# A change to a kernel

A Trainium2 kernel in raw Bass. Each change is traced through the code before it is run; then its result is given, and at the end why.

## The inputs

The reference program's inputs, by name, type and shape:

~~~text
L0_attn_hidden_states: float32 [2, 2048, 256]
L0_attn_Wq: float32 [256, 256]
L0_attn_bq: float32 [256]
L0_attn_Wqa: float32 [256, 16]
L0_attn_bqa: float32 [16]
L0_attn_Wk: float32 [256, 256]
L0_attn_bk: float32 [256]
L0_attn_Wka: float32 [256, 16]
L0_attn_bka: float32 [16]
L0_attn_Wt: float32 [256, 256]
L0_attn_bt: float32 [256]
L0_ffn_norm_weight: float32 [256]
L0_ffn_router_w: float32 [8, 256]
L0_ffn_sw1: float32 [256, 1024]
L0_ffn_sb1: float32 [1024]
L0_ffn_sw2: float32 [1024, 256]
L0_ffn_sb2: float32 [256]
L0_ffn_ew1: float32 [8, 256, 1024]
L0_ffn_eb1: float32 [8, 1024]
L0_ffn_ew2: float32 [8, 1024, 256]
L0_ffn_eb2: float32 [8, 256]
~~~

## The kernel

This version passes the check below. Parts that the changes do not touch are left out, as marked.

~~~python
from contextlib import ExitStack
import numpy as np
import concourse.bass as bass
from concourse import mybir
ALU = mybir.AluOpType
ACT = mybir.ActivationFunctionType
F32 = mybir.dt.float32
F32R = mybir.dt.float32r
BF16 = mybir.dt.bfloat16
I32 = mybir.dt.int32
U32 = mybir.dt.uint32
X = mybir.AxisListType.X
# ... lines 13 to 17 left out
B, S = 2, 2048
T = B * S
NT = T // P
# ... lines 21 to 24 left out
ROWS = {"S": 4, "A": 4, "B": 2, "C": 1}
PATTERN = "BACABBACABACABBACABACACABAC"
NA, NBT, NCT = (PATTERN.count(k) for k in "ABC")
SLOTS = NA + NBT + NCT
# ... lines 29 to 31 left out
SA = 5
SZ = SH - SA
# ... lines 34 to 48 left out
C_CUM = C_RHO + SLOTS * E
# ... lines 50 to 65 left out
def build(nc, x, consts, attn, norm, bt, wpack, b1pack, b2pack, out):
    with ExitStack() as ctx:
# ... lines 68 to 75 left out
        x_sb = sb("x_sb", [P, NT, D])
# ... lines 77 to 101 left out
        slots = sb("slots", [P, SLOTS + 2 * NBT + 4 * NCT])
        eid = sb("eid", [P, SLOTS], I32)
# ... lines 104 to 130 left out
        bcmp = flat[:, 0:(SLOTS + NBT + 2 * NCT) * E].rearrange("p (n e) -> p n e", e=E)
# ... lines 132 to 177 left out
        bk_ = spare[:, 1, 896:1024].rearrange("p (b k h) -> p b k h", b=B, k=KD)
        crow, chi = xin[0:2, 0, 0, 0:D], xin[0:2, 0, 1, 0:D]
        lgT = flat[:, 0:1024].rearrange("p (r n) -> p r n", r=2)
        x_rows = x.rearrange("b (t p) d -> p (b t) d", p=P)
        out_rows = out.rearrange("b (t p) d -> p (b t) d", p=P)
        zs_rows = zs.rearrange("(n p) d -> p n d", p=P)
        ys_rows = ys.rearrange("(k n p) d -> k p n d", k=2, p=P)
        lanes = cst[:, C_LANE:C_LANE + P].rearrange("p (o j) -> p o j", o=1)
        tiles = cst[:, C_TILE:C_TILE + NP].rearrange("p (n o) -> p n o", o=1)
        C_POOL, C_HEAD = 0, D
        C_FOLD, C_SB, C_SUM, C_MAX = 0, 2 * P, 2 * P, 3 * P
        def wide(ap, n):
            return ap.rearrange("p (o n) -> p o n", o=1).to_broadcast([ap.shape[0], P // n, n])
        first_loaded = [sem(f"first_loaded{t}") for t in range(2 * CH)]
        x_loaded = [sem(f"x_loaded{c}") for c in range(NC)]
        cst_loaded, table_loaded, att_loaded, fold_loaded = sem("cst_loaded"), sem("table_loaded"), sem("att_loaded"), sem("fold_loaded")
        nw_loaded, bt_loaded, rw_ready = sem("nw_loaded"), sem("bt_loaded"), sem("rw_ready")
        raw_loaded = [sem("raw_loaded0"), sem("raw_loaded1")]
        b_loaded = [sem("b_loaded0"), sem("b_loaded1")]
        w_hi = [sem("w1_hi"), sem("w2_hi")]
        w_lo = [sem("w1_lo"), sem("w2_lo")]
        xhi_ready, xlo_ready = sem("xhi_ready"), sem("xlo_ready")
        hhi_ready, hlo_ready, rank_read = sem("hhi_ready"), sem("hlo_ready"), sem("rank_read")
        xin_loaded = [sem("xin_loaded0"), sem("xin_loaded1")]
        z_stored = [sem(f"z_stored{i}") for i in range(4)]
        unit_hot_ready, lane_hot_ready, value_hot_ready = sem("unit_hot_ready"), sem("lane_hot_ready"), sem("value_hot_ready")
        found_ps = sem("found_ps")
        y_stored = [sem(f"y_stored{r}") for r in range(4)]
        idx_ready = sem("idx_ready")
        bias_loaded = sem("bias_loaded")
        half_added, bias_added = sem("half_added"), sem("bias_added")
        dve_step, pool_step = sem("dve_step"), sem("pool_step")
        var_ready, rstd_ready, fill_ready = sem("var_ready"), sem("rstd_ready"), sem("fill_ready")
        nmr_ready, xn_even, xn_odd = sem("nmr_ready"), sem("xn_even"), sem("xn_odd")
        xnT_ps, xnT_ready = sem("xnT_ps"), sem("xnT_ready")
        fold_ps, aq_ready = sem("fold_ps"), sem("aq_ready")
        def by_batch(name):
            return [sem(f"{name}{b}") for b in range(B)]
        score_ps, rowmax_ready, rowmaxT_ps = by_batch("score_ps"), by_batch("rowmax_ready"), by_batch("rowmaxT_ps")
        headmax_ready, max_ps, bias_ready = by_batch("headmax_ready"), by_batch("max_ps"), by_batch("bias_ready")
        prob_ready, probT_ps, probT_ready = by_batch("prob_ready"), by_batch("probT_ps"), by_batch("probT_ready")
        pooled_ps, rsum_ready, pooled_div = by_batch("pooled_ps"), by_batch("rsum_ready"), by_batch("pooled_div")
        pooledT_ps, pooled_sb, headed_ps = by_batch("pooledT_ps"), by_batch("pooled_sb"), by_batch("headed_ps")
        gk_ready, key_ps, key_ready = by_batch("gk_ready"), by_batch("key_ps"), by_batch("key_ready")
        mix_ready, m_ps, m_ready, crow_ready = by_batch("mix_ready"), by_batch("m_ps"), by_batch("m_ready"), by_batch("crow_ready")
        proj_ps, x1_ready = sem("proj_ps"), sem("x1_ready")
        var2_ready, zscale_ready = sem("var2_ready"), sem("zscale_ready")
        z_even, z_odd, zT_ps, zT_ready = sem("z_even"), sem("z_odd"), sem("zT_ps"), sem("zT_ready")
        nmr2_ready = sem("nmr2_ready")
        logits_sb, lgT_ps = sem("logits_sb"), sem("lgT_ps")
        logits_ps, el_ready, onehot_ready = sem("logits_ps"), sem("el_ready"), sem("onehot_ready")
        rank_ps, routed = sem("rank_ps"), sem("routed")
        up_ps, hid_ready, down_done, out_done = sem("up_ps"), sem("hid_ready"), sem("down_done"), sem("out_done")
        blkT_ps = sem("blkT_ps")
        combined_half = sem("combined_half")
        token_rows = [sem(f"token_rows{r}") for r in range(RING)]
        combined, out_stored = sem("combined"), sem("out_stored")
        kinds = "S" * SA + PATTERN + "S" * SZ
        NG = len(kinds)
        nrow = [ROWS[k] for k in kinds]
        steps = [4 if k == "C" else 2 * ROWS[k] for k in kinds]
        G0 = [sum(steps[:g]) for g in range(NG + 1)]
        L0 = [sum(2 * r for r in nrow[:g]) for g in range(NG + 1)]
        lows_before = [L0[g] + max(0, j - 2 if kinds[g] == "C" else j) for g in range(NG) for j in range(steps[g])]
        Q0 = [sum(nrow[:g]) for g in range(NG + 1)]
        use = [min(max(g - SA + 1, 0), SLOTS + 1) for g in range(NG)]
        nth = [kinds[:g].count(kinds[g]) for g in range(NG)]
        late_w1 = [g > 0 and kinds[g - 1] + kinds[g] == "CA" for g in range(NG)]
# ... lines 246 to 252 stand in the diff
        by_act = [t for t in range(NT) if t not in by_dve]
        block = ctx.enter_context(nc.Block())
        @block.sync
        def _(sp):
            def load_x(c):
                sp.dma_start(x_sb[:, c * CH:(c + 1) * CH, :],
                             x_rows[:, c * CH:(c + 1) * CH, :]).then_inc(x_loaded[c], 16)
            for t in range(2 * CH):
                sp.dma_start(x_sb[:, t:t + 1, :], x_rows[:, t:t + 1, :]).then_inc(first_loaded[t], 16)
            load_x(2)
            sp.dma_start(cst[:, 0:C_EYE], consts[:, 0:C_EYE]).then_inc(cst_loaded, 16)
            load_x(3)
            sp.dma_start(att[:, 0:A_WQ], attn[:, 0:A_WQ]).then_inc(fold_loaded, 16)
            for c in range(4, NC):
                load_x(c)
            sp.dma_start(att[:, A_WQ:A_ALL], attn[:, A_WQ:A_ALL]).then_inc(att_loaded, 16)
            sp.dma_start(nw[:, :], norm).then_inc(nw_loaded, 16)
            sp.dma_start(cst[:, C_EYE:C_ALL], consts[:, C_EYE:C_ALL]).then_inc(table_loaded, 16)
            sp.dma_start(bt_bc[:, :], bt.to_broadcast([P, D])).then_inc(bt_loaded, 16)
            def matrix(u, h, e):
                if u >= 1:
                    sp.wait_ge(w_lo[h], u)
                src = wpack[e] if isinstance(e, int) else wpack[bass.ds(e, 1)].rearrange("a p n -> (a p) n")
                sp.dma_start(raw[:, h, :], src[:, h * W2:(h + 1) * W2]).then_inc(raw_loaded[h], 16)
            def biases(u, e):
                if isinstance(e, int):
                    one, two = b1pack[e], b2pack[e:e + 1, :]
                else:
                    one, two = b1pack[bass.ds(e, 1)].rearrange("a p n -> (a p) n"), b2pack[bass.ds(e, 1), :]
                sp.dma_start(b1[:, u % 2, :], one).then_inc(b_loaded[u % 2], 16)
                sp.dma_start(b2[:, u % 2, :], two.to_broadcast([P, D])).then_inc(b_loaded[u % 2], 16)
            matrix(0, 0, E)
            matrix(0, 1, E)
            biases(0, E)
            sp.dma_start(b2s[:, :], b2pack[E:E + 1, :].to_broadcast([P, D])).then_inc(bias_loaded, 16)
            for c in range(NC):
                sp.wait_ge(z_even, 2 * (c + 1))
                sp.wait_ge(z_odd, 2 * (c + 1))
                sp.dma_start(zs_rows[:, c * CH:(c + 1) * CH, :],
                             z_sb[:, c * CH:(c + 1) * CH, :]).then_inc(z_stored[c // 2], 16)
            def store_rows(n):
                t = 2 * n
                sp.wait_ge(combined, 2 * n + 2)
                if t >= 4 * SA:
                    sp.wait_ge(out_done, Q0[SA + SLOTS] + t - 4 * SA + 2)
                sp.dma_start(out_rows[:, t:t + 2, :], x_sb[:, t:t + 2, :]).then_inc(out_stored, 16)
            def expert_id(j):
                return sp.value_load(eid[0:1, slot_of[j]:slot_of[j] + 1], min_val=0, max_val=E - 1)
            sp.wait_ge(routed, 1)
            e = expert_id(0)
            matrix(1, 0, e)
            matrix(1, 1, e)
            biases(1, e)
            e = expert_id(1)
            matrix(2, 0, e)
            for j in range(SLOTS):
                g, u = SA + j, j + 1
                matrix(u + 1, 1, e)
                if u + 2 <= SLOTS + 1:
                    after = expert_id(j + 2) if j + 2 < SLOTS else E
                    matrix(u + 2, 0, after)
                sp.wait_ge(out_done, Q0[g])
                biases(u + 1, e)
                e = after
            for r in range(4):
                sp.wait_ge(y_stored[r], 16 * len(range(r, QX, 4)))
            sp.wait_ge(w_lo[1], SLOTS + 2)
# ... lines 320 to 330 left out
        def _(pool):
# ... lines 332 to 346 left out
            def scatter(j, q):
                n = Q0[SA + j] - Q0[SA] + q
                y = unit_of[j] + q
                pool.wait_ge(out_done, Q0[SA + j] + q + 1)
# ... lines 351 to 357 left out
            for j in range(3):
                for q in range(nrow[SA + j]):
                    gather(j, q)
            for j in range(SLOTS):
                if j + 3 < SLOTS:
                    for q in range(nrow[SA + j + 3]):
                        gather(j + 3, q)
                for q in range(nrow[SA + j]):
                    scatter(j, q)
        @block.tensor
        def _(pe):
# ... lines 369 to 503 left out
                mm(psT[:, 1, 0:NT * E], tri_hot[:, 0, :], ones_hot[:], start=True, stop=True)
                mm(psT[:, 1, NT * E:2 * NT * E], tri_hot[:, 1, :], ones_hot[:], start=True, stop=True).then_inc(rank_ps, 1)
            def turn(j):
                pe.wait_ge(xin_loaded[j % 2], 16 * rows_of_side[j])
                if j == 0:
                    pe.wait_ge(idx_ready, 1)
                for q in range(nrow[SA + j]):
                    for k in range(KD):
                        last = nc.tensor.transpose(psT[:, k, q * P:(q + 1) * P], xin[:, j % 2, q, k * P:(k + 1) * P], ident)
                last.then_inc(blkT_ps, 1)
            def find(i):
                pe.wait_ge(lane_hot_ready, i + 1)
                pe.wait_ge(value_hot_ready, i + 1)
                for n in range(PAIRS):
                    last = mm(psT[:, 0, 0:2 * CW], lane_hot[:, i % 2, n, :],
                              value_hot[i % 2][:, n].rearrange("p s c -> p (s c)"),
                              start=(i == 0 and n == 0), stop=(i == NP // PAIRS - 1 and n == PAIRS - 1))
                last.then_inc(found_ps, 1)
            def up_rows(g):
                slot = 2 * use[g] % 4
                pe.wait_ge(w_lo[0], use[g] + 1)
                pe.wait_ge(xlo_ready, g + 1)
                for j in range(2):
                    n = G0[g] + j
                    pe.wait_ge(hid_ready, n - 3)
                    acc = psU[:, n % 4, :]
                    cols = [slice(k * H + j * 512, k * H + (j + 1) * 512) for k in range(KD)]
                    for k in range(KD):
                        mm(acc, xhl[:, k, 0, 0:P], whi[slot][:, cols[k]], start=(k == 0), stop=False)
                        mm(acc, xhl[:, k, 0, 0:P], wlo[slot][:, cols[k]], start=False, stop=False)
                    for k in range(KD):
                        last = mm(acc, xhl[:, k, 1, 0:P], whi[slot][:, cols[k]], start=False, stop=(k == KD - 1))
                    last.then_inc(up_ps, 1)
            def turn_hidden(g):
                for j in range(2):
                    n = G0[g] + 2 + j
                    pe.wait_ge(hid_ready, n - 1)
                    for i in range(4):
                        last = nc.tensor.transpose(psU[:, n % 4, i * P:(i + 1) * P], hid[:, (n - 2) % 4, i * P:(i + 1) * P], ident)
                    last.then_inc(up_ps, 1)
            def up(g, slot, groups=None):
                pe.wait_ge(xhi_ready, g + 1)
                rows, per = nrow[g] * P, 4 // nrow[g]
                for j in groups or range(2 * nrow[g]):
                    n = G0[g] + j
                    if n >= 4:
                        pe.wait_ge(hid_ready, n - 3)
                    for i in range(per):
                        acc = psU[:, n % 4, i * rows:(i + 1) * rows]
                        cols = [slice(k * H + (j * per + i) * P, k * H + (j * per + i + 1) * P) for k in range(KD)]
                        for k in range(KD):
                            mm(acc, whi[slot][:, cols[k]], xhl[:, k, 0, 0:rows], start=(k == 0), stop=False)
                        for k in range(KD):
                            mm(acc, wlo[slot][:, cols[k]], xhl[:, k, 0, 0:rows], start=False, stop=False)
                        if j == 0 and i == 0:
                            pe.wait_ge(xlo_ready, g + 1)
                        for k in range(KD):
                            last = mm(acc, whi[slot][:, cols[k]], xhl[:, k, 1, 0:rows], start=False, stop=(k == KD - 1))
                    last.then_inc(up_ps, 1)
            def down(g, slot):
                rows = nrow[g] * P
                for q in range(nrow[g]):
                    n = Q0[g] + q
                    if n >= 2:
                        pe.wait_ge(out_done, n - 1)
                    acc = psD[:, n % 2, :].rearrange("p (s n) -> p s n", s=2)
                    late = kinds[g] == "S" and g > SA and q == 0
                    if q == nrow[g] - 1 and kinds[g + 1:g + 2] == "C":
# ... lines 572 to 583 stand in the diff
                        if q == 0 and c * rows % 512 == 0:
                            pe.wait_ge(hlo_ready, L0[g] + c * rows // 512 + 1)
                        part = slice(c * rows + q * P, c * rows + (q + 1) * P)
                        return mm(acc[:, 1, :], hlo[:, part], whi[slot][:, c * D:(c + 1) * D], start=False, stop=(c == MH - 1))
                    first = MH - 1 if late else 4 if kinds[g] == "C" else MH
                    early = MH - 2 if late else 4 if kinds[g] == "C" else 0
                    for c in range(first):
                        high(c)
                    if q == nrow[g] - 1 and kinds[g + 1:g + 2] == "C":
                        turn_hidden(g + 1)
                    for c in range(early):
                        rest(c)
                    for c in range(first, MH):
                        high(c)
                    for c in range(early, MH):
                        last = rest(c)
                    last.then_inc(down_done, 1)
                    if g == 0 and q == 2:
                        ranks()
                    if g == FIND:
                        find(1 + q)
                    if g == FIND + 1 and q < 2:
                        find(6 + q)
            pe.wait_ge(fill_ready, 1)
            for _ in range(18):
                mm(psU[:, 3, 0:256], flat[:, 0:P], flat[:, 0:256], start=True, stop=True)
            pe.wait_ge(cst_loaded, 16)
            for q in range(4):
                turn_rows(q)
            fold_query()
            for q in range(4, 8):
                turn_rows(q)
            score(0, 0)
            busy(psU[:, 3, 0:256], 1)
            turn_max(0, 0)
            turn_rows(8)
            spread_max(0, 0)
            turn_rows(9)
            turn_rows(10)
            turn_probs(0, 0)
            turn_rows(11)
            pool_rows(0, 0)
            busy(psU[:, 3, 0:256], 1)
            turn_pooled(0, 0)
            project_pooled(0, 0)
            turn_rows(12)
            turn_rows(13)
            fold_key(0)
            turn_rows(14)
            score(0, 1)
            turn_rows(15)
            turn_max(0, 1)
            busy(psU[:, 3, 0:256], 1)
            spread_max(0, 1)
            score(1, 0)
            turn_probs(0, 1)
            turn_max(1, 0)
            pool_rows(0, 1)
            spread_max(1, 0)
            pe.wait_ge(xnT_ready, NT // 2)
            busy(psT[:, 0, 0:256], 1)
            turn_pooled(0, 1)
            turn_probs(1, 0)
            project_pooled(0, 1)
            pool_rows(1, 0)
            mix(0)
            turn_pooled(1, 0)
            project(0)
# ... lines 652 to 708 left out
            for g in range(NG):
                u = use[g]
                if kinds[g] != "C":
                    pe.wait_ge(w_lo[0], u + 1)
                    up(g, 2 * u % 4, range(4, 8) if g == 0 else None)
                if 0 <= g + 1 - SA < SLOTS:
                    turn(g + 1 - SA)
# ... lines 716 to 722 left out
        def _(act):
# ... lines 724 to 767 left out
            def turned_hi(g):
                rows = nrow[g] * P
                if kinds[g] == "S":
                    if g:
                        act.wait_ge(up_ps, G0[g])
                    else:
                        act.wait_ge(z_stored[0], 32)
                    for k in range(KD):
                        last = nc.scalar.activation(xhl[:, k, 0, :], xT[:, nth[g], k, :], copy)
                else:
                    act.wait_ge(blkT_ps, g - SA + 1)
                    for k in range(KD):
                        last = nc.scalar.activation(xhl[:, k, 0, 0:rows], psT[:, k, 0:rows], copy, scale=nw[:, k:k + 1])
                last.then_inc(xhi_ready, 1)
            def rows_outs(first, end):
                for q in range(first, end):
                    rows_out(q)
            def z_outs(first, end):
                for q in range(first, end):
                    z_out(q)
            normalise_odd(0)
            rows_outs(0, 4)
            normalise_odd(1)
            rows_outs(4, 8)
            normalise_odd(2)
            rows_out(8)
            exponentials(0, 0)
            rows_out(9)
            probs_out(0, 0)
            rows_outs(10, 12)
            pooled_out(0, 0)
            normalise_odd(3)
            rows_outs(12, 16)
            exponentials(0, 1)
            probs_out(0, 1)
            split_hi(0, 0, 0)
            pooled_out(0, 1)
            exponentials(1, 0)
            probs_out(1, 0)
            pooled_out(1, 0)
            mix_out(0)
            split_hi(1, 0, 1)
            exponentials(1, 1)
            z_rows_odd(0)
            probs_out(1, 1)
            act.wait_ge(nw_loaded, 16)
            z_out(0)
            z_out(1)
            pooled_out(1, 1)
            z_out(2)
            mix_out(1)
            z_out(3)
            z_rows_odd(1)
            z_outs(4, 8)
            z_rows_odd(2)
            turned_hi(0)
            z_outs(8, 10)
            def evict(g, j):
                u, rows, per = use[g], nrow[g] * P, 4 // nrow[g]
                n = G0[g] + j
                act.wait_ge(up_ps, n + 1)
                if n >= 4:
                    act.wait_ge(hlo_ready, lows_before[n - 4] + 1)
                if kinds[g] == "C" and j < 2:
                    nc.scalar.activation(hid[:, n % 4, :], psU[:, n % 4, :], copy).then_inc(hid_ready, 1)
                    return
                for i in range(per):
                    m = (j - 2 if kinds[g] == "C" else j) * per + i
# ... lines 836 to 842 stand in the diff
            def hidden(g):
                act.wait_ge(b_loaded[use[g] % 2], 32 * (use[g] // 2 + 1))
                for j in range(steps[g]):
                    evict(g, j)
            act.wait_ge(b_loaded[0], 32)
            act.wait_ge(z_stored[1], 32)
            act.wait_ge(z_stored[2], 32)
            evict(0, 0)
            z_out(10)
            evict(0, 1)
            z_out(11)
            logits_out(0)
            evict(0, 2)
            z_outs(12, 14)
            evict(0, 3)
            z_outs(14, 16)
            logits_out(1)
            def row_values(i):
                act.wait_ge(unit_hot_ready, i + 1)
                nc.scalar.activation(value_hot[i % 2][:, :, 0, :], unit_hot[i % 2][:], copy,
                                     scale=cst[:, C_ROW:C_ROW + 1]).then_inc(value_hot_ready, 1)
            for r in range(2):
                act.wait_ge(lgT_ps, r + 1)
                nc.scalar.activation(
                    pr[:, r * 16:(r + 1) * 16, :].rearrange("p (g i) e -> p i g e", g=4),
                    psT[:, r, :].rearrange("p (i g e) -> p i g e", i=4, g=4)[:, :, :, 0:E],
                    ACT.Exp, scale=-1.0).then_inc(el_ready, 1)
            act.wait_ge(z_stored[3], 32)
            for j in range(4, 8):
                evict(0, j)
            for g in range(NG):
                if g:
                    hidden(g)
                if g == FIND:
                    row_values(2)
                if g + 1 < NG:
                    turned_hi(g + 1)
                if g == FIND:
                    row_values(3)
                    row_values(4)
                    row_values(5)
                if g == FIND - 1:
                    row_values(0)
                    row_values(1)
                if g == FIND + 1:
                    row_values(6)
                    row_values(7)
                    act.wait_ge(found_ps, NP // PAIRS)
                if g == 0:
                    act.wait_ge(rank_ps, 1)
                    nc.scalar.activation(posm[:], psT[:, 1, 0:NT * E].rearrange("p (t e) -> p e t", e=E), copy)
                    nc.scalar.activation(tot[:], psT[:, 1, NT * E:2 * NT * E].rearrange("p (t e) -> p e t", e=E),
                                         copy).then_inc(rank_read, 1)
                if g + 1 < NG and use[g + 1] > use[g]:
                    u = use[g + 1]
                    if g == SA - 1:
                        split_hi(0, u, 2 * u % 4)
                        act.wait_ge(xlo_ready, RING)
                    else:
                        act.wait_ge(down_done, Q0[g])
                    split_hi(1, u, (2 * u + 1) % 4)
                    if u + 1 <= SLOTS + 1 and not late_w1[g + 1]:
                        act.wait_ge(up_ps, G0[g + 1])
                        split_hi(0, u + 1, 2 * (u + 1) % 4)
        @block.vector
        def _(dve):
            count = [0]
            def link(ins):
# ... lines 911 to 1045 left out
            def turned_lo(g):
                dve.wait_ge(xhi_ready, g + 1)
                rows = nrow[g] * P
                for k in range(KD):
                    if kinds[g] == "S":
                        last = V.tensor_tensor(xhl[:, k, 1, :], xT[:, nth[g], k, :], xhl[:, k, 0, :].bitcast(F32), ALU.subtract)
                    else:
                        last = V.scalar_tensor_tensor(xhl[:, k, 1, 0:rows], psT[:, k, 0:rows], nw[:, k:k + 1],
                                                      xhl[:, k, 0, 0:rows].bitcast(F32), ALU.mult, ALU.subtract)
# ... lines 1055 to 1065 left out
            folded_query()
            first_moments(2)
            helpers()
            row_max(0, 0)
            offsets(2)
            normalise_even(16, 20)
            head_max(0, 0)
            normalise_even(20, 24)
            softmax_bias(0, 0)
            stats_of(6)
            first_moments(3)
            reciprocal_sum(0, 0)
            offsets(3)
            normalise_even(24, 28)
            add_groups(0, 0)
            normalise_even(28, 32)
            dve.wait_ge(table_loaded, 16)
            pooled_query(0)
            folded_key(0)
            row_max(0, 1)
            head_max(0, 1)
            softmax_bias(0, 1)
            row_max(1, 0)
            head_max(1, 0)
            reciprocal_sum(0, 1)
            softmax_bias(1, 0)
            add_groups(0, 1)
            pooled_key(0)
            reciprocal_sum(1, 0)
            dve.wait_ge(bt_loaded, 16)
            bias_row(0)
            add_groups(1, 0)
            first_lo(0, 0)
            pooled_query(1)
            add_rows(0)
            folded_key(1)
            add_rows(1)
            add_rows(2)
            row_max(1, 1)
            head_max(1, 1)
            second_moments(0)
            add_rows(4)
            softmax_bias(1, 1)
            z_rows_even(0)
            add_rows(5)
            add_rows(6)
            reciprocal_sum(1, 1)
            V.tensor_copy(rwT.rearrange("p k n -> p (k n)"), rw_in).then_inc(rw_ready, 1)
            first_lo(0, 1)
            add_groups(1, 1)
            pooled_key(1)
            second_moments(1)
            bias_row(1)
            z_rows_even(1)
            first_lo(1, 0)
            add_rows(8)
            add_rows(9)
            first_lo(1, 1)
            add_rows(10)
            second_moments(2)
            add_rows(12)
            z_rows_even(2)
            add_rows(13)
            add_rows(14)
            second_moments(3)
            turned_lo(0)
            z_rows_even(3)
            def low(g, j):
# ... lines 1134 to 1142 stand in the diff
                                ALU.subtract).then_inc(hlo_ready, 1)
            def lows(g, first, end):
                for j in range(first, end):
                    low(g, j)
            def hidden(g):
                if late_w1[g]:
                    low(g, 0)
                    whole_half(use[g] + 1, 0)
                    lows(g, 1, 3)
                    whole_half(use[g] + 1, 1)
                    lows(g, 3, 8)
                else:
                    lows(g, 0, 2 * nrow[g])
            def whole_half(u, n):
                half = slice(n * W2 // 2, (n + 1) * W2 // 2)
                slot = 2 * u % 4
                dve.wait_ge(raw_loaded[0], 16 * (u + 1))
                V.tensor_copy(whi[slot][:, half], raw[:, 0, half]).then_inc(w_hi[0], 1)
                half_lo(0, u, n)
            def out_rows_of(g, q):
                n, u = Q0[g] + q, use[g]
                acc = psD[:, n % 2, :].rearrange("p (s n) -> p s n", s=2)
                if kinds[g] == "S":
                    row = x_sb[:, 4 * nth[g] + q, :]
                    if g > SA:
                        dve.wait_ge(bias_added, NT)
                    dve.wait_ge(down_done, n + 1)
                    V.tensor_tensor(row, acc[:, 0, :], row, ALU.add).then_inc(half_added, 1)
                else:
                    y = n - Q0[SA]
                    row = yo[:, y % 4, :]
                    dve.wait_ge(b_loaded[u % 2], 32 * (u // 2 + 1))
                    dve.wait_ge(down_done, n + 1)
                    if y >= 4:
                        dve.wait_ge(y_stored[y % 4], 16 * (y // 4))
                    V.tensor_tensor(row, acc[:, 0, :], b2[:, u % 2, :], ALU.add).then_inc(half_added, 1)
                dve.wait_ge(half_added, n + 1)
                V.tensor_tensor(row, acc[:, 1, :], row, ALU.add).then_inc(out_done, 1)
            def half_lo(h, u, n):
                half = slice(n * W2 // 2, (n + 1) * W2 // 2)
                slot = (2 * u + h) % 4
                dve.wait_ge(w_hi[h], 2 * u + n + 1)
                last = V.tensor_tensor(wlo[slot][:, half], raw[:, h, half], whi[slot][:, half].bitcast(F32), ALU.subtract)
                if n:
                    last.then_inc(w_lo[h], 1)
            def finish(g):
                u = use[g] + 1
                fresh = g + 1 < NG and use[g + 1] == u
                ahead = fresh and u + 1 <= SLOTS + 1 and not late_w1[g + 1]
                if g + 1 < NG:
                    turned_lo(g + 1)
                if nrow[g] == 4:
                    if g == SA - 1:
                        half_lo(0, u, 0)
                        half_lo(0, u, 1)
                    out_rows_of(g, 0)
                    if fresh:
                        half_lo(1, u, 0)
                    out_rows_of(g, 1)
                    if fresh:
                        half_lo(1, u, 1)
                    out_rows_of(g, 2)
                    if ahead:
                        half_lo(0, u + 1, 0)
                        half_lo(0, u + 1, 1)
                    if kinds[g + 1] != "C":
                        out_rows_of(g, 3)
                    if kinds[g] == "A" and kinds[g + 1] != "C":
                        shared_bias(nth[g])
                else:
                    half_lo(1, u, 0)
                    half_lo(1, u, 1)
                    for q in range(nrow[g]):
# ... lines 1216 to 1219 left out
            def shared_bias(i):
                if i == 0:
                    dve.wait_ge(bias_loaded, 16)
                    dve.wait_ge(out_done, 4 * SA)
# ... lines 1224 to 1237 left out
            lows(0, 0, 4)
# ... lines 1239 to 1242 left out
            lows(0, 4, 8)
# ... lines 1244 to 1305 left out
            def experts_of_slots():
                rho = cst[:, C_RHO:C_RHO + SLOTS * E].rearrange("p (n e) -> p n e", e=E)
                first = 0
                for row, skip in ((0, 0), (1, NA), (2, NA + NBT)):
                    n = SLOTS - skip
# ... lines 1311 to 1315 left out
                four, two, one = slots[:, 0:SLOTS], slots[:, SLOTS:SLOTS + nB], slots[:, SLOTS + nB:SLOTS + nB + nC]
                more, most = slots[:, SLOTS + nB + nC:SLOTS + 2 * nB + nC], slots[:, SLOTS + 2 * nB + nC:SLOTS + 2 * nB + 2 * nC]
# ... lines 1318 to 1324 left out
                link(V.tensor_scalar(four, four, float(E - 1), None, ALU.min))
                V.tensor_copy(eid[:], four).then_inc(routed, 1)
            def lane_and_unit():
                whole = pos[:].rearrange("p k t -> p (k t)")
                units, rest = part[:, 0, :], part[:, 1, :]
                V.tensor_scalar(units, whole, 7, None, ALU.logical_shift_right)
                link(V.tensor_scalar(rest, whole, P - 1, None, ALU.bitwise_and))
                V.tensor_copy(place[:, 0, :], units)
                link(V.tensor_copy(place[:, 1, :], rest))
            def hot(i):
                pair = slice(i * PAIRS, (i + 1) * PAIRS)
                unit, lane = (place[:, s, pair].rearrange("p (n o) -> p n o", o=1) for s in range(2))
                if i >= 2:
                    dve.wait_ge(found_ps, i - 1)
                V.tensor_tensor(unit_hot[i % 2][:], lanes[:, :, 0:CW].to_broadcast([P, PAIRS, CW]),
                                unit.to_broadcast([P, PAIRS, CW]), ALU.is_equal).then_inc(unit_hot_ready, 1)
                V.tensor_tensor(lane_hot[:, i % 2], lanes.to_broadcast([P, PAIRS, P]),
                                lane.to_broadcast([P, PAIRS, P]), ALU.is_equal)
                dve.wait_ge(unit_hot_ready, i + 1)
                V.tensor_tensor(value_hot[i % 2][:, :, 1, :], unit_hot[i % 2][:],
                                tiles[:, pair].to_broadcast([P, PAIRS, CW]), ALU.mult).then_inc(lane_hot_ready, 1)
            def rows_of_slots():
                dve.wait_ge(found_ps, NP // PAIRS)
                row, tile = psT[:, 0, 0:CW], psT[:, 0, CW:2 * CW]
                V.tensor_copy(found[:, 0, :], row)
                link(V.tensor_scalar(found[:, 1, :], row, 0.0, float(2 * T + 1), ALU.is_equal, ALU.mult))
                link(V.scalar_tensor_tensor(found[:, 2, :], tile, float(P), found[:, 0, :], ALU.mult, ALU.add))
                V.scalar_tensor_tensor(dst[:], found[:, 2, :], -1.0, found[:, 1, :], ALU.add, ALU.add).then_inc(idx_ready, 1)
                dve.wait_ge(idx_ready, 1)
                V.tensor_scalar(src[:], dst[:], T - 1, None, ALU.bitwise_and).then_inc(idx_ready, 1)
            counts()
            out_rows_of(0, 2)
            out_rows_of(0, 3)
            low(1, 0)
            places()
            lows(1, 1, 4)
            experts_of_slots()
            lows(1, 4, 8)
            whole_positions()
            out_rows_of(1, 0)
            own_positions()
            out_rows_of(1, 1)
            lane_and_unit()
            turned_lo(2)
            out_rows_of(1, 2)
            hot(0)
            out_rows_of(1, 3)
            hot(1)
            hidden(2)
            for q in range(4):
                hot(2 + q)
                out_rows_of(2, q)
                if q == 0:
                    turned_lo(3)
            lows(3, 0, 4)
            hot(6)
            lows(3, 4, 8)
            out_rows_of(3, 0)
            hot(7)
            out_rows_of(3, 1)
            turned_lo(4)
            out_rows_of(3, 2)
            out_rows_of(3, 3)
            rows_of_slots()
            for g in range(4, SA + SLOTS):
                hidden(g)
                if kinds[g] == "C":
                    out_rows_of(g - 1, 3)
# ... lines 1393 to 1401 stand in the diff
                        if k:
                            dve.wait_ge(combined_half, t + 1)
                        V.scalar_tensor_tensor(x_sb[:, t, :], ring[r][:, k, i, :], top[:, 6 + k, t:t + 1], x_sb[:, t, :],
# ... lines 1405 to 1419 stand in the diff
    p = np.arange(P)
    c[:, C_ID:C_ID + P] = np.eye(P)
    c[:, C_TRI:C_TRI + P] = p[:, None] < p[None, :]
    c[:, C_ONE:C_ONE + P] = 1
    c[:, C_EYE:C_EYE + KD * D] = np.eye(D).reshape(KD, P, D).transpose(1, 0, 2).reshape(P, KD * D)
    feature = np.arange(KD)[None, :, None] * P + p[:, None, None]
    c[:, C_HM:C_HM + KD * NH] = (feature // (D // NH) == np.arange(NH)).reshape(P, KD * NH)
    c[:, C_IOTA:C_IOTA + NT * E] = np.tile(np.arange(E), NT)
    c[:, C_SCAN:C_SCAN + E * NT] = np.tile(np.arange(NT) > 0, E)
    c[:, C_THR:C_THR + E * MAXU] = np.tile(np.arange(MAXU) * P, E)
    first = np.concatenate([np.arange(NA) * 4 * P, ROW_B + np.arange(NBT) * 2 * P, ROW_C + np.arange(NCT) * P])
    c[:, C_RHO:C_RHO + SLOTS * E] = np.repeat(first, E)
    c[:, C_CUM:C_CUM + 3 * E] = np.tile(np.arange(E) > 0, 3)
    c[:, C_LANE:C_LANE + P] = np.arange(P)
    c[:, C_TILE:C_TILE + NP] = np.arange(NP)
    c[:, C_ROW] = p + 1
    c[1, C_HILO] = -1
    return c
def rows_first(m):
    return np.ascontiguousarray(m.reshape(KD, P, -1).transpose(1, 0, 2).reshape(P, -1))
def kernel(**inputs):
    import concourse.bacc as bacc
    from concourse.bass_utils import run_bass_kernel_spmd
    a = {k: np.asarray(v) for k, v in inputs.items()}
    A, F = "L0_attn_", "L0_ffn_"
    heads = lambda m: np.concatenate([m, np.zeros((D, 32 - NH), np.float32)], 1)
    head_bias = lambda v: np.concatenate([v, np.zeros(32 - NH, np.float32)] * 4)[:, None]
    attn = np.concatenate([
        rows_first(a[A + "Wq"].T), rows_first(heads(a[A + "Wqa"])), rows_first(heads(a[A + "Wka"])),
        rows_first(a[A + "bq"]), rows_first(a[A + "bk"]),
        rows_first(np.concatenate([a[F + "router_w"].T, np.zeros((D, 32 - E), np.float32)], 1)), head_bias(a[A + "bqa"]), head_bias(a[A + "bka"]),
        rows_first(a[A + "Wq"]), rows_first(a[A + "Wk"]), rows_first(a[A + "Wt"]), rows_first(a[A + "Wk"].T)], 1)
    w1 = np.concatenate([a[F + "ew1"], a[F + "sw1"][None]])
    w2 = np.concatenate([a[F + "ew2"], a[F + "sw2"][None]])
    w1 = w1.reshape(E + 1, KD, P, H).transpose(0, 2, 1, 3).reshape(E + 1, P, W2)
    w2 = w2.reshape(E + 1, MH, P, D).transpose(0, 2, 1, 3).reshape(E + 1, P, W2)
    arrays = {
        "x": a[A + "hidden_states"],
        "consts": constants(),
        "attn": attn,
        "norm": rows_first(a[F + "norm_weight"]),
        "bt": a[A + "bt"][None],
        "wpack": np.concatenate([w1, w2], 2),
        "b1pack": np.concatenate([a[F + "eb1"], a[F + "sb1"][None]]).reshape(E + 1, MH, P).transpose(0, 2, 1),
        "b2pack": np.concatenate([a[F + "eb2"], a[F + "sb2"][None]]),
    }
    nc = bacc.Bacc("TRN2", target_bir_lowering=False, num_devices=1)
    feeds, args = {}, []
    for name, v in arrays.items():
        v = np.ascontiguousarray(v)
        feeds["in_" + name] = v
        args.append(nc.dram_tensor("in_" + name, v.shape, mybir.dt.from_np(v.dtype), kind="ExternalInput").ap())
    out = nc.dram_tensor("out", (B, S, D), F32, kind="ExternalOutput").ap()
    build(nc, *args, out)
    return run_bass_kernel_spmd(nc, [feeds], core_ids=[0]).results[0]["out"]
~~~

## The check

Each version is built for the chip and then run in the instruction-level simulator with its race detector on. The run must end, and the outputs must be finite and agree with the reference within bounds. A version can fail by a data race, a semaphore race, a deadlock, NaN or inf, wrong values, a read of memory that it has not written, or a refusal by the build. The simulator fills memory that was never written with NaN and refuses most reads of bytes that still belong to an earlier tile.

## Change 1, to the kernel above

~~~diff
--- before.py
+++ after.py
@@ -246,7 +246,8 @@
         slot_of = [nth[g] + {"A": 0, "B": NA, "C": NA + NBT}[kinds[g]] for g in range(SA, SA + SLOTS)]
         unit_of = [{"A": 4 * nth[g], "B": 4 * NA + 2 * nth[g], "C": 4 * NA + 2 * NBT + nth[g]}[kinds[g]]
                    for g in range(SA, SA + SLOTS)]
-        casts = [4 + sum(2 * nrow[f] for f in range(g) if kinds[f] in "BC") for g in range(NG)]
+        high_by_dve = [j < 4 if g == 0 else kinds[g] in "BC" or (g >= SA + SLOTS and j % 4 == 3) for g in range(NG) for j in range(2 * nrow[g])]
+        casts = [sum(high_by_dve[:i + 1]) for i in range(L0[NG - 1] + 2 * nrow[-1])]
         QX = Q0[SA + SLOTS] - Q0[SA]
         rows_of_side = [sum(nrow[SA + i] for i in range(j + 1) if i % 2 == j % 2) for j in range(SLOTS)]
         by_dve = [t for a, z in GRP for t in range(a, z) if t % 2 == 0 or (z <= 16 and t == z - 1)]
@@ -572,12 +573,11 @@
                         up_rows(g + 1)
                     def high(c):
                         if q == 0 and c * rows % 512 == 0:
-                            if g == 0 and c < 4:
-                                pe.wait_ge(hhi_ready, c + 1)
-                            elif nrow[g] == 4:
-                                pe.wait_ge(hid_ready, G0[g] + c + 1)
+                            j = c * rows // 512
+                            if high_by_dve[L0[g] + j]:
+                                pe.wait_ge(hhi_ready, casts[L0[g] + j])
                             else:
-                                pe.wait_ge(hhi_ready, casts[g] + c * rows // 512 + 1)
+                                pe.wait_ge(hid_ready, G0[g] + j + 1)
                         part = slice(c * rows + q * P, c * rows + (q + 1) * P)
                         mm(acc, hhi[:, part], wpair[slot][:, :, c * D:(c + 1) * D], start=(c == 0), stop=False)
                     def rest(c):
@@ -836,7 +836,7 @@
                     acc = psU[:, n % 4, i * rows:(i + 1) * rows]
                     last = nc.scalar.activation(hid[:, n % 4, i * rows:(i + 1) * rows], acc, ACT.Relu,
                                                 bias=b1[:, u % 2, m:m + 1])
-                    if rows == 512 and (g or j >= 4):
+                    if rows == 512 and not high_by_dve[L0[g] + j]:
                         last = nc.scalar.activation(hhi[:, j * 512:(j + 1) * 512], acc, ACT.Relu,
                                                     bias=b1[:, u % 2, m:m + 1])
                 last.then_inc(hid_ready, 1)
@@ -1134,9 +1134,9 @@
                 n = G0[g] + (j + 2 if kinds[g] == "C" else j)
                 part = slice(j * 512, (j + 1) * 512)
                 dve.wait_ge(hid_ready, n + 1)
-                if nrow[g] < 4 or (g == 0 and j < 4):
+                if high_by_dve[L0[g] + j]:
                     V.tensor_copy(hhi[:, part], hid[:, n % 4, :]).then_inc(hhi_ready, 1)
-                    dve.wait_ge(hhi_ready, (casts[g] if g else 0) + j + 1)
+                    dve.wait_ge(hhi_ready, casts[L0[g] + j])
                     if kinds[g] == "C":
                         dve.wait_ge(down_done, Q0[g])
                 V.tensor_tensor(hlo[:, part], hid[:, n % 4, :], hhi[:, part].bitcast(F32),
@@ -1393,9 +1393,10 @@
                     shared_bias(nth[g - 1])
                 finish(g)
             def combine(n, summed):
+                t = min(2 * n + 2, summed)
                 r = n % RING
                 dve.wait_ge(token_rows[r], 32 * (n // RING + 1))
-                dve.wait_ge(out_done, Q0[SA + SLOTS] + max(0, 2 * n + 2 - 4 * SA) if summed else 4 * SA)
+                dve.wait_ge(out_done, Q0[SA + SLOTS] + t - 4 * SA if t > max(2 * n, 4 * SA) else 4 * SA)
                 for k in range(2):
                     for i in range(2):
                         t = 2 * n + i
@@ -1405,15 +1406,20 @@
                                                ALU.mult, ALU.add).then_inc(combined if k else combined_half, 1)
             done = 0
             for g in range(SA + SLOTS, NG):
-                hidden(g)
+                lows(g, 0, 2)
+                combine(done, 4 * nth[g])
+                lows(g, 2, 5)
+                combine(done + 1, 4 * nth[g])
+                lows(g, 5, 8)
+                done += 2
                 if g + 1 < NG:
                     turned_lo(g + 1)
                 for q in range(4):
                     if 2 * done > 4 * nth[g] + q:
                         dve.wait_ge(combined, 4 * nth[g] + q + 1)
                     out_rows_of(g, q)
-                    while done < NT // 2 and done < 2 * (4 * (g - SA - SLOTS) + q + 1):
-                        combine(done, 2 * done + 2 <= 4 * nth[g] + q + 1)
+                    if done < NT // 2:
+                        combine(done, 4 * nth[g] + q + 1)
                         done += 1
 def constants():
     c = np.zeros((P, C_ALL), np.float32)
~~~

### Trace

**Step 1. The hunks.**
- Hunk 1: `casts`, a per-unit table, becomes a per-half-step table built from `high_by_dve`, both indexed by `L0[g] + j`.
- Hunk 2: PE's `high(c)` picks its wait, `hhi_ready` or `hid_ready`, from that table.
- Hunk 3: ACT's `evict` skips its second activation into `hhi` where the table names DVE.
- Hunk 4: DVE's `low` copies `hid` to `hhi` where the table says so, and waits on `hhi_ready` at `casts[L0[g] + j]`.
- Hunk 5: `combine(n, summed)` takes a tile count instead of a flag, and its `out_done` threshold changes.
- Hunk 6: in the last shared units, combines go between the `low` calls, and one follows each output row. This touches `x_sb`, `ring`, `combined`, `combined_half` and `token_rows`.

**Step 2. Sizes.** `PATTERN` has 27 letters: 12 A, 8 B, 7 C. NT = 32 tiles. `by_dve`/`store_rows` use tiles up to 31, and four-row S units cover them in 8, so the trailing S units are g = 32, 33, 34 with `nth` 5, 6, 7. Q0[5] = 20 and Q0[32] = 20 + 48 + 16 + 7 = 91.

**Step 3. Is the table aligned?** The comprehension emits `2 * nrow[g]` entries per g, and `L0[g]` sums `2 * r`, so entry `L0[g] + j` belongs to (g, j). The conditional parses as `j < 4` for g = 0, otherwise B/C or the trailing rule. `casts` has `L0[NG-1] + 2*nrow[-1]` entries, which covers the last (34, 7).
For g = 0, casts is 1, 2, 3, 4, equal to the old `j + 1`. For the first B (g = 5), A/S units 1 to 4 add nothing, so it gives 5..8, as the old 4 + j + 1 did. C contributes two entries, and its `low` runs j = 0, 1. At g = 32, j = 0..2 are False and j = 3 adds one; j = 7 adds the second.

**Step 4. Do all three engines agree on who writes `hhi`?** ACT writes `hhi` when `rows == 512 and not high_by_dve[L0[g] + j]`. DVE writes on the complement. For rows below 512 only DVE writes, and the table is True there. For A and S, g = 1..31, it is False, so ACT writes as before. C's `evict` has j up to 3 with two table entries, but `rows == 512` short-circuits before the lookup. No part is written twice or left out.

**Step 5. PE's waits.** For 512 rows, `c * rows // 512` is c. At g = 32, c = 3, PE waits for `hhi_ready` at the count reached by the DVE copy for j = 3, and for c = 7 likewise. For c = 4, `hid_ready >= G0[g] + 5` is incremented by `last`, which is now the `hhi` activation for that j. For c = 3, `last` is the `hid` activation, whose consumer is DVE's `hid_ready` wait. For B, j = 0..3 come at even c; for C, at c = 0 and 4. `hhi_ready` has one incrementing engine, so no other increment can meet these waits.
The first row of a late S unit runs high 0..6, rest 0..5, high 7, rest 6 and 7. `rest(c)` needs `hlo_ready`, which `low` gives in order 0..7. No cycle appears.

**Step 6. Can DVE's new copy at (32, 3) overwrite `hhi` still being read by down(31)?** DVE waits `hid_ready >= n + 1`, which follows ACT's `up_ps >= n + 1`. The loop issues `up(g)`, and its down lies in omitted lines; the `hlo` write for the same step sits behind the same `hid_ready` wait and needs the same protection. The Trainium skill says matmuls complete in program order, so `up_ps` for the new unit covers earlier downs if they were issued before. ACT's former write had that same chain, and DVE's copy comes later than it would have.
`hid[n % 4]` reuse waits on `hlo_ready`, incremented after the copy, and the copy is itself waited on. `psU` reuse uses `hid_ready`, incremented by the last reader on ACT. The copy is SBUF to SBUF with the B-unit operand shapes, so no new PSUM access arises.

**Step 7. Are the combines complete and in order?** g = 32: combines 0, 1 among the lows, then 2, 3, 4, 5. g = 33: 6, 7, then 8..11. g = 34: 12, 13, then 14, 15, and the guard `done < NT // 2` stops the rest. All 16 run once, ascending, so `combined` counts stay t + 1 and ring rotation is unchanged.

**Step 8. Thresholds against row sums.** Tile t >= 20 is summed when `out_done` reaches 91 + t - 19.
- combine(0, 20) through combine(8, 25): t is at most 18, so the wait is 20; tiles 0..17 came from units 0..4.
- combine(9, 26): t = 20, not above 20; wait 20, tiles 18, 19.
- combine(10, 27): t = 22, wait 93: tiles 20, 21 are done.
- combine(11, 28): wait 95, tiles 22, 23.
- combine(12, 28): 97; combine(13, 28): 99. Unit 33 has taken `out_done` to exactly 99 by its own rows.
- combine(14, 29): t = 29 > 28, wait 100, which is tile 28. Tile 29 is not yet summed.
- combine(15, 30): t = 30, not above 30; wait 20; tiles 30, 31 unsummed.

No threshold exceeds what DVE has already issued, so DVE does not block on itself.

**Step 9. The reverse order, combine then sum.** At g = 34, q = 1, 30 > 29, so `combined >= 30` is awaited and combine(14) has issued it. q = 2 waits 31, q = 3 waits 32, both from combine(15). At q = 0, 28 > 28 is false, and tile 28 has not been combined. For g = 32 and 33, `2 * done` never exceeds the tile. Each overlap is ordered by a semaphore.

**Step 10. combine(0) and (1) now precede `out_rows_of(32, 0)`, which holds `bias_added >= NT`. Is the bias write to `x_sb` still ordered?** The last `shared_bias` call is for nth 11, at g = 31 before `finish(31)`. `finish(31)` then issues `out_rows_of(31, 0)`, whose `half_added >= n + 1` wait is on a later DVE instruction. The Trainium skill says the VectorE queue is strict FIFO, so that later completion implies the bias additions completed. The body of `shared_bias` is omitted, but its placement is printed.

**Step 11. Could combine(0)'s earlier `token_rows` wait hang?** The printed Pool scatters need `out_done` up to Q0[31] + 1 = 91, issued by `finish(31)` before this. The token gather lines are omitted; nothing printed makes Pool depend on unit 32. PE stalls on `hhi_ready` and ACT on `hlo_ready` at most while DVE waits.

**Step 12. Stores.** `store_rows` waits `combined >= 2n + 2` and, from tile 20, `out_done` at 91 + t - 18. Tiles 30, 31 wait for 103, the last increment. Whichever update comes last is covered, so an earlier combine cannot expose a partial row.

**Step 13. Weighing.** No fault was found. The riskiest new access is the bias-to-combine update of `x_sb` in combine(0), closed by `dve.wait_ge(half_added, n + 1)` in unit 31's output. Next is DVE's `hhi` copy at j = 3, closed for PE by `pe.wait_ge(hhi_ready, casts[L0[g] + j])`. Omitted token-gather waits and any unseen use of the old `casts` leave some doubt. The forecast is a pass.

Verdict before the run: it passes the check (chance of passing: 88 in 100).

### Result

The version passed the check.

## Why change 1 passed

A near version failed with a data race:

~~~text
RaceCondition: Single-core race (core 0)
READ(x_sb) without proper synchronization with prior op WRITE(x_sb) which is DVE instruction #1116, but this READ is only synchronized with DVE instructions through #1115.
Prior Instruction I-10109 : DVE TensorTensor wait:S[half_added]>=100 out=[dt.float32@x_sb_set+7168:[[8192, 128], [1, 256]]] in=[dt.float32@psD_set+768:[[1024, 128], [1, 256]], dt.float32@x_sb_set+7168:[[8192, 128], [1, 256]]] op=AluOpType.add  update:S[out_done]++1
[cut]
~~~

From that version to this one:

~~~diff
--- before.py
+++ after.py
@@ -1394,7 +1394,8 @@
                 finish(g)
             def combine(n, summed):
+                t = min(2 * n + 2, summed)
                 r = n % RING
                 dve.wait_ge(token_rows[r], 32 * (n // RING + 1))
-                dve.wait_ge(out_done, Q0[SA + SLOTS] + max(0, 2 * n + 2 - 4 * SA) if summed else 4 * SA)
+                dve.wait_ge(out_done, Q0[SA + SLOTS] + t - 4 * SA if t > max(2 * n, 4 * SA) else 4 * SA)
                 for k in range(2):
                     for i in range(2):
@@ -1407,7 +1408,7 @@
             for g in range(SA + SLOTS, NG):
                 lows(g, 0, 2)
-                combine(done, 2 * done + 2 <= 4 * nth[g])
+                combine(done, 4 * nth[g])
                 lows(g, 2, 5)
-                combine(done + 1, 2 * done + 4 <= 4 * nth[g])
+                combine(done + 1, 4 * nth[g])
                 lows(g, 5, 8)
                 done += 2
@@ -1419,5 +1420,5 @@
                     out_rows_of(g, q)
                     if done < NT // 2:
-                        combine(done, 2 * done + 2 <= 4 * nth[g] + q + 1)
+                        combine(done, 4 * nth[g] + q + 1)
                         done += 1
 def constants():
~~~

The fragile place is `combine(14, ...)` in the last unit, g = 34, right after `out_rows_of(34, 0)`. It covers tiles 28 and 29, but only tile 28 has just been summed.

The near run shows the danger. Offset 7168 / 256 is tile 28, and `half_added>=100` marks n = 99, so the prior write is that second sum, DVE #1116. It raises `out_done` to 100. The old test `2 * done + 2 <= 4 * nth[g] + q + 1` was 30 <= 29, false, so the wait fell to `4 * SA` = 20. The reader is cut from the message; likely it is the first `scalar_tensor_tensor` of `combine(14)`.

Now `t = min(2 * n + 2, summed)` gives 29, above max(28, 20), so the wait is 91 + 29 - 20 = 100, exactly that sum's increment. The rule, from the message and from the Trainium skill on VectorE, is that program order alone does not make a same-engine read-after-write safe.

The earlier kernel also straddled once: at g = 33, q = 2, `combine(13)` waited only for 20 with tile 26 just summed (98). `combine(12)` stood between, and its `combined_half` waits needed instructions issued after that sum.

The trace in hindsight. The forecast was right. Step 8 decided it, by working out `combine(14, 29)` to a wait of 100, tile 28's own sum. Recounted: Q0[32] = 91, the thresholds 93, 95, 97, 99 and 100, the `combined` waits 30, 31, 32, and the final 103 all hold. Step 6 rested on the left-out placement of `down` against `up`, step 10 on the left-out body of `shared_bias`, step 11 on left-out gather waits. The pass settles these doubts for the simulator only; the chip was not run.

To carry over. When in-place updates of the same tiles are interleaved more finely, check the pair that straddles the boundary of what is already summed: a yes/no flag for the whole pair can drop the wait for its first tile, and VectorE issue order does not replace it.
